# A change to a kernel

A Trainium2 kernel in raw Bass. Each change is traced through the code before it is run; then its result is given, and at the end why.

## The inputs

From the reference program:

~~~python
kernel_name = 'mk_conv_preact_d2_conv_nchw256_r4_9e6244'
_drawn_inputs = setup_inputs
def setup_inputs(seed: int=0):
    np.random.seed(seed)
    _w = jnp.asarray
    def _rec_inputs():
        import jax
        import jax.numpy as jnp
        _gk = jax.random.key(seed)
        x = -0.000125 + 0.9999 * jax.random.normal(jax.random.fold_in(_gk, 1), (2, 64, 64, 64), jnp.float32)
        return x
    x = _rec_inputs()
    def _L0_conv_setup():
        import jax, jax.numpy as jnp
        import numpy as np
        B, N, D = (2, 64, 64)
        key = jax.random.key(seed)
        ks = jax.random.split(key, 9)
        s = 1.0 / np.sqrt(D)
        return {'pair_repr': jax.random.normal(ks[0], (B, N, N, D), dtype=jnp.float32), 'Wa': jax.random.uniform(ks[1], (D, D), jnp.float32, -s, s), 'ba': jax.random.uniform(ks[2], (D,), jnp.float32, -s, s), 'Wb': jax.random.uniform(ks[3], (D, D), jnp.float32, -s, s), 'bb': jax.random.uniform(ks[4], (D,), jnp.float32, -s, s), 'Wg': jax.random.uniform(ks[5], (D, D), jnp.float32, -s, s), 'bg': jax.random.uniform(ks[6], (D,), jnp.float32, -s, s), 'Wo': jax.random.uniform(ks[7], (D, D), jnp.float32, -s, s), 'bo': jax.random.uniform(ks[8], (D,), jnp.float32, -s, s)}
    _L0_conv_all = _L0_conv_setup()
    _L0_conv_in = {k: v for k, v in _L0_conv_all.items() if k in ('Wa', 'ba', 'Wb', 'bb', 'Wg', 'bg', 'Wo', 'bo')}
    del _L0_conv_all
    def _L1_conv_setup():
        import jax, jax.numpy as jnp
        import numpy as np
        from jax import lax
        B, C, H, W = (8, 64, 32, 32)
        KS = 4
        key = jax.random.key(seed)
        x = jax.random.normal(key, (B, C, H, W), dtype=jnp.float32)
        k1 = jnp.array([1.0, 3.0, 3.0, 1.0], dtype=jnp.float32)
        k2 = jnp.outer(k1, k1)
        k2 = k2 / k2.sum() * 4.0
        filt = jnp.broadcast_to(k2[None, None, :, :], (C, 1, KS, KS)).astype(jnp.float32)
        return {'x': x, 'filt': filt}
    _L1_conv_all = _L1_conv_setup()
    _L1_conv_in = {k: v for k, v in _L1_conv_all.items() if k in ('filt',)}
    del _L1_conv_all
    return {'x': x, 'L0_conv_Wa': _L0_conv_in['Wa'], 'L0_conv_ba': _L0_conv_in['ba'], 'L0_conv_Wb': _L0_conv_in['Wb'], 'L0_conv_bb': _L0_conv_in['bb'], 'L0_conv_Wg': _L0_conv_in['Wg'], 'L0_conv_bg': _L0_conv_in['bg'], 'L0_conv_Wo': _L0_conv_in['Wo'], 'L0_conv_bo': _L0_conv_in['bo'], 'L1_conv_filt': _L1_conv_in['filt']}
def setup_inputs(seed=0):
    import zlib
    import numpy as np
    out = dict(_drawn_inputs(seed))
    spreads = {}
    factors = {}
    for name, (base, spread) in spreads.items():
        noise = np.random.default_rng([zlib.crc32(name.encode()), seed]).standard_normal(out[name].shape)
        drawn = base * np.exp(spread * noise) if base else spread * noise
        out[name] = jnp.asarray(drawn.astype(out[name].dtype))
    for name, factor in factors.items():
        out[name] = (out[name] * factor).astype(out[name].dtype)
    return out
~~~

## The kernel

This version passes the check below.

~~~python
import numpy as np
import concourse.bass as bass
from concourse import mybir
from contextlib import ExitStack
def shape_constants():
    p = np.arange(128)
    pair = (p % 32) // 2
    ident = np.eye(128, dtype=np.float32)
    average = (pair[:, None] == pair[None, :]).astype(np.float32) / 8
    eighths = np.full((128, 128), 0.125, np.float32)
    select = (pair[:, None] == np.arange(16)[None, :]).astype(np.float32)
    return np.concatenate([ident, average, eighths, select], axis=1)
def preact_pair_mix_blur(nc, x, filt, weights, bias_cols, bias_rows, consts, out):
    fp32 = mybir.dt.float32
    ALU = mybir.AluOpType
    ACT = mybir.ActivationFunctionType
    B, C, H, D = x.shape
    PAIRS = B * C // 2
    WAVES = 4
    WP = PAIRS // WAVES
    GP = 8
    CH = GP // 2
    GROUPS = PAIRS // GP
    Q = 128 // (2 * WP)
    ROWS = H // Q
    SLABS = 2 * WP
    EPS = 1e-5
    x_nat = x.rearrange("b (g t) j d -> (t j) (b g) d", t=2)
    mid = nc.dram_tensor("x1_scratch", (B, C, H, D), fp32, kind="Internal").ap()
    mid_nat = mid.rearrange("b (g t) j d -> (t j) (b g) d", t=2)
    def wave_of(t, w):
        b, h = divmod(w, WAVES // B)
        return t[b, h * SLABS:(h + 1) * SLABS, :, :]
    def slab_view(t, w):
        return wave_of(t, w).rearrange("s (q r) d -> q s (r d)", q=Q)
    ctx = ExitStack()
    with ctx:
        def sb(name, shape):
            return ctx.enter_context(nc.sbuf_tensor(name, shape, fp32))
        def pb(name, shape):
            return ctx.enter_context(nc.psum_tensor(name, shape, fp32))
        def sem(name):
            return ctx.enter_context(nc.semaphore(name))
        const = sb("const", [128, 400])
        ident, average = const[:, 0:128], const[:, 128:256]
        eighths, select = const[:, 256:384], const[:, 384:400]
        wbd = sb("wbd", [128, 4, 128])
        W_A, W_G, W_B, W_O = (wbd[:, n, :] for n in range(4))
        bcol = sb("bcol", [128, 2])
        brow = sb("brow", [128, 2, D])
        ftap = sb("ftap", [128, 2, 16])
        fsum = sb("fsum", [128, 2, 2])
        xslab = sb("xslab", [128, WAVES, ROWS * D])
        xnat = sb("xnat", [128, PAIRS, D])
        xn = sb("xn", [128, PAIRS, D])
        xb = sb("xb", [128, PAIRS, D])
        rt = sb("rt", [128, GROUPS, CH * 128])
        abd = sb("abd", [128, 2, CH, 2, 2, 64])
        bsb = sb("bsb", [128, GROUPS, CH, 128])
        gate = sb("gate", [128, GROUPS, CH * 128])
        zt = sb("zt", [128, GROUPS, CH * 128])
        x1 = sb("x1", [128, PAIRS, D])
        x1s = sb("x1s", [128, 2, ROWS + 1, D])
        y = sb("y", [128, 2, ROWS, D])
        stats = sb("stats", [128, 2, WAVES, 2, 6])
        mv = sb("mv", [128, 2, WAVES, 2])
        mean = sb("mean", [128, 2, WAVES])
        dev = sb("dev", [128, 2, WAVES])
        spread = sb("spread", [128, 2, WAVES])
        veps = sb("veps", [128, 2, WAVES])
        rstd = sb("rstd", [128, 2, WAVES])
        nmr = sb("nmr", [128, 2, WAVES])
        sel = sb("sel", [128, WAVES, 2, WP])
        scal = sb("scal", [128, WAVES, 2, WP])
        coef = sb("coef", [128, 2, 6])
        half = sb("half", [128, WAVES])
        ps_t = pb("ps_t", [128, 512])
        ps_a = pb("ps_a", [128, 512])
        ps_b = pb("ps_b", [128, 512])
        ps_g = pb("ps_g", [128, 512])
        ps_ab = pb("ps_ab", [128, 512])
        ps_o = pb("ps_o", [128, 512])
        ps_s = pb("ps_s", [128, 512])
        const_in, weights_in, filt_in = sem("const_in"), sem("weights_in"), sem("filt_in")
        slab_in = [sem(f"slab_in{w}") for w in range(WAVES)]
        nat_in = [sem(f"nat_in{w}") for w in range(WAVES)]
        mid_out = [sem(f"mid_out{w}") for w in range(WAVES)]
        mid_in = [sem(f"mid_in{w}") for w in range(WAVES)]
        stored = [sem(f"stored{w}") for w in range(WAVES)]
        zeros_set = sem("zeros_set")
        abd_zeroed = sem("abd_zeroed")
        dve_step = sem("dve_step")
        to_stat = sem("to_stat")
        stat_done = sem("stat_done")
        veps_done, rstd_done = sem("veps_done"), sem("rstd_done")
        scal_ready = sem("scal_ready")
        norm_pool, norm_dve, norm_act = sem("norm_pool"), sem("norm_dve"), sem("norm_act")
        xb_ready = sem("xb_ready")
        t_done, rt_ready = sem("t_done"), sem("rt_ready")
        a_done, abd_ready = sem("a_done"), sem("abd_ready")
        b_done, bsb_ready = sem("b_done"), sem("bsb_ready")
        g_done, gate_ready = sem("g_done"), sem("gate_ready")
        ab_done, zt_ready = sem("ab_done"), sem("zt_ready")
        o_done, x1_ready = sem("o_done"), sem("x1_ready")
        coef_ready, base_ready, y_ready = sem("coef_ready"), sem("base_ready"), sem("y_ready")
        block = ctx.enter_context(nc.Block())
        XJOBS = [range(0, 1), range(1, WAVES)]
        job_first = [0, 3] + [6 + 2 * w for w in range(WAVES)]
        POOL0, DVE0, ACT0 = range(0, 3), range(3, 6), range(6, 8)
        @block.sync
        def _(sp):
            for w in range(WAVES):
                sp.dma_start(xslab[:, w, :], slab_view(x, w)).then_inc(slab_in[w], 16)
                sp.dma_start(xnat[:, w * WP:(w + 1) * WP, :],
                             x_nat[:, w * WP:(w + 1) * WP, :]).then_inc(nat_in[w], 16)
            def store(w):
                sp.wait_ge(y_ready, w + 1)
                sp.dma_start(slab_view(out, w),
                             y[:, w % 2, :, :].rearrange("p r d -> p (r d)")).then_inc(stored[w], 16)
            for w in range(WAVES):
                for n in range(2):
                    g = 2 * w + n
                    sp.wait_ge(x1_ready, g + 1)
                    sp.dma_start(mid_nat[:, g * GP:(g + 1) * GP, :],
                                 x1[:, g * GP:(g + 1) * GP, :]).then_inc(mid_out[w], 16)
                    if n == 0 and w >= 2:
                        store(w - 2)
                sp.wait_ge(mid_out[w], 32)
                if w >= 2:
                    sp.wait_ge(y_ready, w - 1)
                rows = wave_of(mid, w)
                for q in range(Q):
                    n = ROWS + 1 if q < Q - 1 else ROWS
                    sp.dma_start(x1s[q * SLABS:(q + 1) * SLABS, w % 2, 0:n, :],
                                 rows[:, q * ROWS:q * ROWS + n, :]).then_inc(mid_in[w], 16)
            for w in range(WAVES - 2, WAVES):
                store(w)
            for w in range(WAVES):
                sp.wait_ge(stored[w], 16)
        @block.gpsimd
        def _(pool):
            nc.gpsimd.memset(wbd[0:64, :, 64:128], 0.0).then_inc(zeros_set, 1)
            pool.wait_ge(zeros_set, 1)
            nc.gpsimd.memset(wbd[64:128, :, 0:64], 0.0).then_inc(zeros_set, 1)
            pool.wait_ge(zeros_set, 2)
            nc.gpsimd.memset(half[:], -0.5).then_inc(zeros_set, 1)
            pool.wait_ge(zeros_set, 3)
            def inverse_root(job, k, ws):
                pool.wait_ge(veps_done, job + 1)
                nc.gpsimd.tensor_tensor(rstd[:, k, ws.start:ws.stop], veps[:, k, ws.start:ws.stop],
                                        half[:, 0:len(ws)], ALU.pow).then_inc(rstd_done, 1)
            def normalise(pairs):
                for p in pairs:
                    w, n = divmod(p, WP)
                    last = nc.gpsimd.tensor_scalar(xn[:, p, :], xnat[:, p, :], scal[:, w, 0, n:n + 1],
                                                   scal[:, w, 1, n:n + 1], ALU.mult, ALU.add)
                last.then_inc(norm_pool, 1)
            def add_bo(g):
                nc.gpsimd.tensor_tensor(
                    xb[:, g * GP:(g + 1) * GP, :], xnat[:, g * GP:(g + 1) * GP, :],
                    brow[:, 1:2, :].broadcast_to([128, GP, D]), ALU.add).then_inc(xb_ready, 1)
            inverse_root(0, 0, XJOBS[0])
            pool.wait_ge(nat_in[0], 16)
            pool.wait_ge(scal_ready, 1)
            normalise(POOL0)
            normalise(range(GP, 2 * GP))
            pool.wait_ge(weights_in, 16 * 6)
            inverse_root(1, 0, XJOBS[1])
            add_bo(0)
            pool.wait_ge(scal_ready, 2)
            for g in range(2, GROUPS):
                if g % 2 == 0:
                    pool.wait_ge(nat_in[g // 2], 16)
                normalise(range(g * GP, (g + 1) * GP))
                add_bo(g - 1)
                if g % 2 == 1 and g >= 5:
                    inverse_root(2 + (g - 5) // 2, 1, range((g - 5) // 2, (g - 5) // 2 + 1))
            add_bo(GROUPS - 1)
            for w in range(2, WAVES):
                inverse_root(2 + w, 1, range(w, w + 1))
        @block.scalar
        def _(act):
            act.dma_start(const[:], consts).then_inc(const_in, 16)
            for h in range(2):
                half_ = slice(64 * h, 64 * h + 64)
                act.dma_start(wbd[half_, :, half_], weights).then_inc(weights_in, 16)
                act.dma_start(bcol[half_, :], bias_cols).then_inc(weights_in, 16)
            for n in range(2):
                act.dma_start(brow[:, n, :], bias_rows[n:n + 1, :].broadcast_to([128, D])).then_inc(weights_in, 16)
            for h in range(2):
                for q in range(Q):
                    act.dma_start(ftap[q * SLABS:(q + 1) * SLABS, h, :],
                                  filt[h * SLABS:(h + 1) * SLABS, :]).then_inc(filt_in, 16)
            act.wait_ge(scal_ready, 1)
            act.wait_ge(nat_in[0], 16)
            for p in ACT0:
                last = nc.scalar.activation(xn[:, p, :], xnat[:, p, :], ACT.Identity,
                                            bias=scal[:, 0, 1, p:p + 1], scale=scal[:, 0, 0, p:p + 1])
            last.then_inc(norm_act, 1)
            def transposed_out(g):
                act.wait_ge(t_done, g + 1)
                nc.scalar.activation(rt[:, g, :], ps_t[:], ACT.Copy).then_inc(rt_ready, 1)
            def a_out(g):
                act.wait_ge(a_done, g + 1)
                if g >= 2:
                    act.wait_ge(ab_done, g - 1)
                src = ps_a[:].rearrange("p (c t j) -> p c t j", c=CH, t=2)
                for p2 in range(2):
                    for i2 in range(2):
                        last = nc.scalar.activation(
                            abd[64 * i2:64 * i2 + 64, g % 2, :, p2, i2, :],
                            src[64 * p2:64 * p2 + 64, :, i2, :], ACT.Identity,
                            bias=bcol[64 * p2:64 * p2 + 64, 0:1])
                last.then_inc(abd_ready, 1)
            def gate_out(g):
                act.wait_ge(g_done, g + 1)
                nc.scalar.activation(gate[:, g, :], ps_g[:], ACT.Sigmoid,
                                     bias=bcol[:, 1:2]).then_inc(gate_ready, 1)
            def filter_base(w):
                act.wait_ge(coef_ready, w + 1)
                if w >= 2:
                    act.wait_ge(stored[w - 2], 16)
                nc.scalar.activation(y[:, w % 2, :, :], x1s[:, w % 2, 0:ROWS, :], ACT.Identity,
                                     bias=coef[:, w % 2, 4:5], scale=coef[:, w % 2, 0:1]).then_inc(base_ready, 1)
            act.wait_ge(weights_in, 16 * 6)
            act.wait_ge(abd_zeroed, 1)
            transposed_out(0)
            for g in range(GROUPS):
                a_out(g)
                gate_out(g)
                if g + 1 < GROUPS:
                    transposed_out(g + 1)
                if g >= 4 and g % 2 == 0:
                    filter_base((g - 4) // 2)
            for w in range(WAVES - 2, WAVES):
                filter_base(w)
        @block.vector
        def _(dve):
            steps = [0]
            def link(ins):
                steps[0] += 1
                ins.then_inc(dve_step, 1)
                dve.wait_ge(dve_step, steps[0])
            products = [0]
            def product_done():
                products[0] += 1
                dve.wait_ge(stat_done, products[0])
            def partition_stats(k, w, src):
                for n in range(2):
                    last = nc.vector.bn_stats(stats[:, k, w, n, :], src[:, n * 512:(n + 1) * 512])
                link(last)
                return nc.vector.bn_aggr(mv[:, k, w, :], stats[:, k, w, :, :].rearrange("p a b -> p (a b)"))
            def group_stats(k, ws):
                s = slice(ws.start, ws.stop)
                n = len(ws)
                product_done()
                link(nc.vector.tensor_copy(mean[:, k, s], ps_s[:, 0:n]))
                link(nc.vector.tensor_tensor(dev[:, k, s], mv[:, k, s, 0], mean[:, k, s], ALU.subtract))
                link(nc.vector.tensor_tensor(dev[:, k, s], dev[:, k, s], dev[:, k, s], ALU.mult))
                nc.vector.tensor_tensor(spread[:, k, s], dev[:, k, s], mv[:, k, s, 1], ALU.add).then_inc(to_stat, 1)
                product_done()
                nc.vector.tensor_scalar_add(veps[:, k, s], ps_s[:, 0:n], EPS).then_inc(veps_done, 1)
            def minus_mean_rstd(job, k, ws):
                s = slice(ws.start, ws.stop)
                dve.wait_ge(rstd_done, job + 1)
                link(nc.vector.scalar_tensor_tensor(nmr[:, k, s], mean[:, k, s], -1.0, rstd[:, k, s],
                                                    ALU.mult, ALU.mult))
            def select_pairs(ws):
                for w in ws:
                    nc.vector.tensor_scalar(sel[:, w, 0, :], select, rstd[:, 0, w:w + 1], None, ALU.mult)
                    last = nc.vector.tensor_scalar(sel[:, w, 1, :], select, nmr[:, 0, w:w + 1], None, ALU.mult)
                last.then_inc(to_stat, 1)
            def scalars_out(ws):
                product_done()
                n = len(ws) * 2 * WP
                nc.vector.tensor_copy(scal[:, ws.start:ws.stop, :, :].rearrange("p w k n -> p (w k n)"),
                                      ps_s[:, 0:n]).then_inc(scal_ready, 1)
            def b_out(g):
                dve.wait_ge(b_done, g + 1)
                nc.vector.tensor_tensor(
                    bsb[:, g, :, :].rearrange("p c (t l) -> p (c t) l", t=2),
                    ps_b[:].rearrange("p (n l) -> p n l", l=D),
                    brow[:, 0:1, :].broadcast_to([128, GP, D]), ALU.add).then_inc(bsb_ready, 1)
            def z_out(g):
                dve.wait_ge(gate_ready, g + 1)
                dve.wait_ge(ab_done, g + 1)
                nc.vector.tensor_tensor(zt[:, g, :], ps_ab[:], gate[:, g, :], ALU.mult).then_inc(zt_ready, 1)
            def x1_out(g):
                dve.wait_ge(o_done, g + 1)
                dve.wait_ge(xb_ready, g + 1)
                nc.vector.tensor_tensor(
                    x1[:, g * GP:(g + 1) * GP, :], ps_o[:].rearrange("p (n e) -> p n e", e=D),
                    xb[:, g * GP:(g + 1) * GP, :], ALU.add).then_inc(x1_ready, 1)
            def filter_stats(w):
                dve.wait_ge(mid_in[w], 16 * Q)
                partition_stats(1, w, x1s[:, w % 2, 0:ROWS, :].rearrange("p r d -> p (r d)")).then_inc(to_stat, 1)
            def filter_coefs(w):
                h, r = w % 2, w % 2
                minus_mean_rstd(2 + w, 1, range(w, w + 1))
                nc.vector.tensor_copy(x1s[(Q - 1) * SLABS:128, r, ROWS, :],
                                      mean[(Q - 1) * SLABS:128, 1, w:w + 1].broadcast_to([SLABS, D]))
                nc.vector.tensor_scalar(coef[:, r, 4:6], fsum[:, h, :], nmr[:, 1, w:w + 1], None, ALU.mult)
                taps = ftap[:, h, :].rearrange("p (a b) -> p a b", a=4)[:, 1:4:2, 1:4:2]
                link(nc.vector.tensor_scalar(coef[:, r, 0:4].rearrange("p (a b) -> p a b", a=2), taps,
                                             rstd[:, 1, w:w + 1], None, ALU.mult))
                nc.vector.tensor_scalar_add(coef[:, r, 0:1], coef[:, r, 0:1], 1.0).then_inc(coef_ready, 1)
            def filter_taps(w):
                r = w % 2
                dve.wait_ge(base_ready, w + 1)
                whole, left, edge = y[:, r, :, :], y[:, r, :, 0:D - 1], y[:, r, :, D - 1:D]
                here, below = x1s[:, r, 0:ROWS, :], x1s[:, r, 1:ROWS + 1, :]
                link(nc.vector.scalar_tensor_tensor(left, here[:, :, 1:D], coef[:, r, 1:2], left, ALU.mult, ALU.add))
                link(nc.vector.tensor_scalar(edge, edge, coef[:, r, 5:6], None, ALU.add))
                link(nc.vector.scalar_tensor_tensor(whole, below, coef[:, r, 2:3], whole, ALU.mult, ALU.add))
                nc.vector.scalar_tensor_tensor(left, below[:, :, 1:D], coef[:, r, 3:4], left, ALU.mult,
                                               ALU.add).then_inc(y_ready, 1)
            for r in range(2):
                nc.vector.memset(abd[0:64, r, :, :, 1, :], 0.0)
                last = nc.vector.memset(abd[64:128, r, :, :, 0, :], 0.0)
            last.then_inc(abd_zeroed, 1)
            for job, ws in enumerate(XJOBS[:1]):
                dve.wait_ge(slab_in[0], 16)
                partition_stats(0, 0, xslab[:, 0, :]).then_inc(to_stat, 1)
                group_stats(0, ws)
                minus_mean_rstd(0, 0, ws)
                dve.wait_ge(const_in, 16)
                select_pairs(ws)
                scalars_out(ws)
            dve.wait_ge(dve_step, steps[0])
            dve.wait_ge(scal_ready, 1)
            dve.wait_ge(nat_in[0], 16)
            for p in DVE0:
                last = nc.vector.tensor_scalar(xn[:, p, :], xnat[:, p, :], scal[:, 0, 0, p:p + 1],
                                               scal[:, 0, 1, p:p + 1], ALU.mult, ALU.add)
            last.then_inc(norm_dve, 1)
            for w in XJOBS[1]:
                dve.wait_ge(slab_in[w], 16)
                last = partition_stats(0, w, xslab[:, w, :])
            last.then_inc(to_stat, 1)
            dve.wait_ge(filt_in, 16 * 2 * Q)
            for h in range(2):
                taps = ftap[:, h, :].rearrange("p (a b) -> p a b", a=4)[:, 1:4:2, 1:4:2]
                nc.vector.tensor_reduce(fsum[:, h, 0:1], taps, mybir.AxisListType.XY, ALU.add)
                link(nc.vector.tensor_reduce(fsum[:, h, 1:2], taps[:, :, 1:2], mybir.AxisListType.XY, ALU.add))
                link(nc.vector.tensor_scalar(fsum[:, h, 1:2], fsum[:, h, 1:2], -1.0, None, ALU.mult))
            dve.wait_ge(weights_in, 16 * 6)
            for g in range(GROUPS + 1):
                if g < GROUPS:
                    b_out(g)
                if g == 0:
                    group_stats(0, XJOBS[1])
                    minus_mean_rstd(1, 0, XJOBS[1])
                    select_pairs(XJOBS[1])
                    scalars_out(XJOBS[1])
                if g >= 1:
                    x1_out(g - 1)
                if g < GROUPS:
                    z_out(g)
                if g >= 3 and g % 2 == 1:
                    filter_stats((g - 3) // 2)
                    group_stats(1, range((g - 3) // 2, (g - 3) // 2 + 1))
                    filter_coefs((g - 3) // 2)
                if g >= 4 and g % 2 == 0:
                    filter_taps((g - 4) // 2)
            for w in range(WAVES - 1, WAVES):
                filter_stats(w)
                group_stats(1, range(w, w + 1))
                filter_coefs(w)
                filter_taps(w)
        @block.tensor
        def _(pe):
            stat = [0]
            def stat_product(lhs, rhs, n):
                stat[0] += 1
                pe.wait_ge(to_stat, stat[0])
                nc.tensor.matmul(ps_s[:, 0:n], lhs, rhs, start=True, stop=True).then_inc(stat_done, 1)
            def transposes(g):
                if g == 0:
                    pe.wait_ge(norm_dve, 1)
                    pe.wait_ge(norm_act, 1)
                pe.wait_ge(norm_pool, g + 1)
                if g >= 1:
                    pe.wait_ge(rt_ready, g)
                for c in range(CH):
                    p = g * GP + 2 * c
                    last = nc.tensor.transpose(ps_t[:, c * 128:(c + 1) * 128],
                                               xn[:, p:p + 2, :].rearrange("p n d -> p (n d)"), ident)
                last.then_inc(t_done, 1)
            def product_a(g):
                pe.wait_ge(rt_ready, g + 1)
                if g >= 1:
                    pe.wait_ge(abd_ready, g)
                nc.tensor.matmul(ps_a[:], W_A, rt[:, g, :], start=True, stop=True).then_inc(a_done, 1)
            def product_b(g):
                if g >= 1:
                    pe.wait_ge(bsb_ready, g)
                for c in range(CH):
                    last = nc.tensor.matmul(ps_b[:, c * 128:(c + 1) * 128], rt[:, g, c * 128:(c + 1) * 128], W_B,
                                            start=True, stop=True)
                last.then_inc(b_done, 1)
            def product_g(g):
                if g >= 1:
                    pe.wait_ge(gate_ready, g)
                nc.tensor.matmul(ps_g[:], W_G, rt[:, g, :], start=True, stop=True).then_inc(g_done, 1)
            def product_ab(g):
                pe.wait_ge(abd_ready, g + 1)
                pe.wait_ge(bsb_ready, g + 1)
                if g >= 1:
                    pe.wait_ge(zt_ready, g)
                for c in range(CH):
                    for p2 in range(2):
                        last = nc.tensor.matmul(
                            ps_ab[64 * p2:64 * p2 + 64, c * 128:(c + 1) * 128],
                            bsb[:, g, c, 64 * p2:64 * p2 + 64],
                            abd[:, g % 2, c, p2, :, :].rearrange("p t j -> p (t j)"), start=True, stop=True)
                last.then_inc(ab_done, 1)
            def product_o(g):
                pe.wait_ge(zt_ready, g + 1)
                if g >= 1:
                    pe.wait_ge(x1_ready, g)
                for c in range(CH):
                    last = nc.tensor.matmul(ps_o[:, c * 128:(c + 1) * 128], zt[:, g, c * 128:(c + 1) * 128], W_O,
                                            start=True, stop=True)
                last.then_inc(o_done, 1)
            def stats_of(k, ws, part):
                s = slice(ws.start, ws.stop)
                if part == 0:
                    stat_product(average, mv[:, k, s, 0], len(ws))
                elif part == 1:
                    stat_product(average, spread[:, k, s], len(ws))
                else:
                    stat_product(eighths, sel[:, s, :, :].rearrange("p w k n -> p (w k n)"), len(ws) * 2 * WP)
            pe.wait_ge(const_in, 16)
            for part in range(3):
                stats_of(0, XJOBS[0], part)
            transposes(0)
            stats_of(0, XJOBS[1], 0)
            pe.wait_ge(weights_in, 16 * 6)
            pe.wait_ge(zeros_set, 2)
            for g in range(GROUPS + 1):
                w = (g - 3) // 2
                if g < GROUPS:
                    product_a(g)
                    product_b(g)
                    product_g(g)
                if g == 0:
                    stats_of(0, XJOBS[1], 1)
                if g + 1 < GROUPS and g == 0:
                    transposes(g + 1)
                    stats_of(0, XJOBS[1], 2)
                elif g + 1 < GROUPS:
                    transposes(g + 1)
                if g >= 1:
                    product_o(g - 1)
                if g < GROUPS:
                    product_ab(g)
                if g >= 3 and g % 2 == 1:
                    stats_of(1, range(w, w + 1), 0)
                    stats_of(1, range(w, w + 1), 1)
            w = WAVES - 1
            stats_of(1, range(w, w + 1), 0)
            stats_of(1, range(w, w + 1), 1)
_BLUR_TAPS = 16
def kernel(x, L0_conv_Wa, L0_conv_ba, L0_conv_Wb, L0_conv_bb, L0_conv_Wg, L0_conv_bg, L0_conv_Wo, L0_conv_bo,
           L1_conv_filt):
    import concourse.bacc as _bacc
    from concourse.bass_utils import run_bass_kernel_spmd as _run
    c = np.ascontiguousarray
    arrays = {
        "x": c(x),
        "filt": c(np.asarray(L1_conv_filt).reshape(-1, _BLUR_TAPS)),
        "weights": c(np.stack([L0_conv_Wa, L0_conv_Wg, L0_conv_Wb, L0_conv_Wo], axis=1)),
        "bias_cols": c(np.stack([L0_conv_ba, L0_conv_bg], axis=1)),
        "bias_rows": c(np.stack([L0_conv_bb, L0_conv_bo], axis=0)),
        "consts": shape_constants(),
    }
    nc = _bacc.Bacc("TRN2", target_bir_lowering=False, num_devices=1)
    args = [nc.dram_tensor(n, a.shape, mybir.dt.from_np(a.dtype), kind="ExternalInput").ap()
            for n, a in arrays.items()]
    out = nc.dram_tensor("out", arrays["x"].shape, mybir.dt.float32, kind="ExternalOutput").ap()
    preact_pair_mix_blur(nc, *args, out)
    return _run(nc, [arrays], core_ids=[0]).results[0]["out"]
~~~

## The check

Each version is built for the chip and then run in the instruction-level simulator with its race detector on. The run must end, and the outputs must be finite and agree with the reference within bounds. A version can fail by a data race, a semaphore race, a deadlock, NaN or inf, wrong values, a read of memory that it has not written, or a refusal by the build. The simulator fills memory that was never written with NaN and refuses most reads of bytes that still belong to an earlier tile. The race detector takes semaphore waits and drains, with what follows from them, as order. Queue order serves between TensorE's matmuls and transposes, except in the row-tile case below; on another engine it does not order a compute instruction's write after an earlier compute instruction's read, whatever the distance. It also counts as data races, when nothing orders them, two engines on one PSUM bank and 32-partition quadrant, reads included; two matmuls from different row tiles of one tiling mode into one bank and quadrant; and two Pool instructions in which different Q7 cores both read or both write the same 16 partitions, the cores being counted from each operand's start partition. A wait on an engine's compute instruction covers its earlier compute instructions. Most reads of SBUF or PSUM bytes last written under another tensor's name are refused, padding included.

## Change 1, to the kernel above

~~~diff
--- before.py
+++ after.py
@@ -9,8 +9,17 @@
     average = (pair[:, None] == pair[None, :]).astype(np.float32) / 8
     eighths = np.full((128, 128), 0.125, np.float32)
     select = (pair[:, None] == np.arange(16)[None, :]).astype(np.float32)
-    return np.concatenate([ident, average, eighths, select], axis=1)
-def preact_pair_mix_blur(nc, x, filt, weights, bias_cols, bias_rows, consts, out):
+    return [average, eighths, select, ident]
+def parameter_rows(Wa, ba, Wb, bb, Wg, bg, Wo, bo, filt):
+    weights = np.zeros((128, 4, 128), np.float32)
+    for n, m in enumerate((Wa, Wg, Wb, Wo)):
+        weights[:64, n, :64] = m
+        weights[64:, n, 64:] = m
+    cols = np.tile(np.stack([ba, bg], axis=1), (2, 1))
+    rows = np.tile(np.concatenate([bb, bo])[None, :], (128, 1))
+    taps = np.asarray(filt).reshape(2, 32, 16).transpose(1, 0, 2).reshape(32, 32)
+    return [weights.reshape(128, 512), cols, rows, np.tile(taps, (4, 1))]
+def preact_pair_mix_blur(nc, x, params, out):
     fp32 = mybir.dt.float32
     ALU = mybir.AluOpType
     ACT = mybir.ActivationFunctionType
@@ -41,14 +50,14 @@
             return ctx.enter_context(nc.psum_tensor(name, shape, fp32))
         def sem(name):
             return ctx.enter_context(nc.semaphore(name))
-        const = sb("const", [128, 400])
-        ident, average = const[:, 0:128], const[:, 128:256]
-        eighths, select = const[:, 256:384], const[:, 384:400]
-        wbd = sb("wbd", [128, 4, 128])
-        W_A, W_G, W_B, W_O = (wbd[:, n, :] for n in range(4))
-        bcol = sb("bcol", [128, 2])
-        brow = sb("brow", [128, 2, D])
-        ftap = sb("ftap", [128, 2, 16])
+        par = sb("par", [128, params.shape[1]])
+        ends = np.cumsum([0, 128, 128, WP, 128, 4 * 128, 2, 2 * D, 2 * 16]).tolist()
+        average, eighths, select, ident, wbd, bcol, brow, ftap = (
+            par[:, a:b] for a, b in zip(ends, ends[1:]))
+        MASKS = ends[4]
+        W_A, W_G, W_B, W_O = (wbd[:, 128 * n:128 * n + 128] for n in range(4))
+        brow = brow.rearrange("p (n d) -> p n d", n=2)
+        ftap = ftap.rearrange("p (h k) -> p h k", h=2)
         fsum = sb("fsum", [128, 2, 2])
         xslab = sb("xslab", [128, WAVES, ROWS * D])
         xnat = sb("xnat", [128, PAIRS, D])
@@ -70,6 +79,7 @@
         veps = sb("veps", [128, 2, WAVES])
         rstd = sb("rstd", [128, 2, WAVES])
         nmr = sb("nmr", [128, 2, WAVES])
+        warm = sb("warm", [128, 1])
         sel = sb("sel", [128, WAVES, 2, WP])
         scal = sb("scal", [128, WAVES, 2, WP])
         coef = sb("coef", [128, 2, 6])
@@ -81,13 +91,13 @@
         ps_ab = pb("ps_ab", [128, 512])
         ps_o = pb("ps_o", [128, 512])
         ps_s = pb("ps_s", [128, 512])
-        const_in, weights_in, filt_in = sem("const_in"), sem("weights_in"), sem("filt_in")
+        masks_in, params_in = sem("masks_in"), sem("params_in")
         slab_in = [sem(f"slab_in{w}") for w in range(WAVES)]
-        nat_in = [sem(f"nat_in{w}") for w in range(WAVES)]
+        nat_in = [sem(f"nat_in{g}") for g in range(GROUPS)]
         mid_out = [sem(f"mid_out{w}") for w in range(WAVES)]
         mid_in = [sem(f"mid_in{w}") for w in range(WAVES)]
         stored = [sem(f"stored{w}") for w in range(WAVES)]
-        zeros_set = sem("zeros_set")
+        half_set = sem("half_set")
         abd_zeroed = sem("abd_zeroed")
         dve_step = sem("dve_step")
         to_stat = sem("to_stat")
@@ -104,15 +114,24 @@
         o_done, x1_ready = sem("o_done"), sem("x1_ready")
         coef_ready, base_ready, y_ready = sem("coef_ready"), sem("base_ready"), sem("y_ready")
         block = ctx.enter_context(nc.Block())
-        XJOBS = [range(0, 1), range(1, WAVES)]
-        job_first = [0, 3] + [6 + 2 * w for w in range(WAVES)]
+        XJOBS = [range(0, 1), range(1, 2), range(2, WAVES)]
         POOL0, DVE0, ACT0 = range(0, 3), range(3, 6), range(6, 8)
         @block.sync
         def _(sp):
-            for w in range(WAVES):
+            def load_slab(w):
                 sp.dma_start(xslab[:, w, :], slab_view(x, w)).then_inc(slab_in[w], 16)
-                sp.dma_start(xnat[:, w * WP:(w + 1) * WP, :],
-                             x_nat[:, w * WP:(w + 1) * WP, :]).then_inc(nat_in[w], 16)
+            def load_nat(g):
+                sp.dma_start(xnat[:, g * GP:(g + 1) * GP, :],
+                             x_nat[:, g * GP:(g + 1) * GP, :]).then_inc(nat_in[g], 16)
+            load_slab(0)
+            sp.dma_start(par[:, 0:MASKS], params[:, 0:MASKS]).then_inc(masks_in, 16)
+            load_nat(0)
+            load_nat(1)
+            sp.dma_start(par[:, MASKS:], params[:, MASKS:]).then_inc(params_in, 16)
+            for w in range(1, WAVES):
+                load_slab(w)
+                load_nat(2 * w)
+                load_nat(2 * w + 1)
             def store(w):
                 sp.wait_ge(y_ready, w + 1)
                 sp.dma_start(slab_view(out, w),
@@ -139,17 +158,14 @@
                 sp.wait_ge(stored[w], 16)
         @block.gpsimd
         def _(pool):
-            nc.gpsimd.memset(wbd[0:64, :, 64:128], 0.0).then_inc(zeros_set, 1)
-            pool.wait_ge(zeros_set, 1)
-            nc.gpsimd.memset(wbd[64:128, :, 0:64], 0.0).then_inc(zeros_set, 1)
-            pool.wait_ge(zeros_set, 2)
-            nc.gpsimd.memset(half[:], -0.5).then_inc(zeros_set, 1)
-            pool.wait_ge(zeros_set, 3)
+            nc.gpsimd.memset(half[:], -0.5).then_inc(half_set, 1)
+            pool.wait_ge(half_set, 1)
             def inverse_root(job, k, ws):
                 pool.wait_ge(veps_done, job + 1)
                 nc.gpsimd.tensor_tensor(rstd[:, k, ws.start:ws.stop], veps[:, k, ws.start:ws.stop],
                                         half[:, 0:len(ws)], ALU.pow).then_inc(rstd_done, 1)
-            def normalise(pairs):
+            def normalise(g, pairs):
+                pool.wait_ge(nat_in[g], 16)
                 for p in pairs:
                     w, n = divmod(p, WP)
                     last = nc.gpsimd.tensor_scalar(xn[:, p, :], xnat[:, p, :], scal[:, w, 0, n:n + 1],
@@ -160,37 +176,28 @@
                     xb[:, g * GP:(g + 1) * GP, :], xnat[:, g * GP:(g + 1) * GP, :],
                     brow[:, 1:2, :].broadcast_to([128, GP, D]), ALU.add).then_inc(xb_ready, 1)
             inverse_root(0, 0, XJOBS[0])
-            pool.wait_ge(nat_in[0], 16)
             pool.wait_ge(scal_ready, 1)
-            normalise(POOL0)
-            normalise(range(GP, 2 * GP))
-            pool.wait_ge(weights_in, 16 * 6)
+            normalise(0, POOL0)
+            normalise(1, range(GP, 2 * GP))
             inverse_root(1, 0, XJOBS[1])
-            add_bo(0)
-            pool.wait_ge(scal_ready, 2)
-            for g in range(2, GROUPS):
-                if g % 2 == 0:
-                    pool.wait_ge(nat_in[g // 2], 16)
-                normalise(range(g * GP, (g + 1) * GP))
-                add_bo(g - 1)
-                if g % 2 == 1 and g >= 5:
-                    inverse_root(2 + (g - 5) // 2, 1, range((g - 5) // 2, (g - 5) // 2 + 1))
-            add_bo(GROUPS - 1)
+            pool.wait_ge(params_in, 16)
+            for g in range(GROUPS):
+                if g + 2 < GROUPS:
+                    pool.wait_ge(scal_ready, min((g + 2) // 2 + 1, 3))
+                    normalise(g + 2, range((g + 2) * GP, (g + 3) * GP))
+                add_bo(g)
+                if g == 0:
+                    inverse_root(2, 0, XJOBS[2])
+                if g == 4:
+                    inverse_root(3, 1, range(0, 1))
+                if g == 6:
+                    inverse_root(4, 1, range(1, 2))
             for w in range(2, WAVES):
-                inverse_root(2 + w, 1, range(w, w + 1))
+                inverse_root(3 + w, 1, range(w, w + 1))
         @block.scalar
         def _(act):
-            act.dma_start(const[:], consts).then_inc(const_in, 16)
-            for h in range(2):
-                half_ = slice(64 * h, 64 * h + 64)
-                act.dma_start(wbd[half_, :, half_], weights).then_inc(weights_in, 16)
-                act.dma_start(bcol[half_, :], bias_cols).then_inc(weights_in, 16)
-            for n in range(2):
-                act.dma_start(brow[:, n, :], bias_rows[n:n + 1, :].broadcast_to([128, D])).then_inc(weights_in, 16)
-            for h in range(2):
-                for q in range(Q):
-                    act.dma_start(ftap[q * SLABS:(q + 1) * SLABS, h, :],
-                                  filt[h * SLABS:(h + 1) * SLABS, :]).then_inc(filt_in, 16)
+            act.wait_ge(half_set, 1)
+            nc.scalar.activation(warm[:], half[:, 0:1], ACT.Sigmoid)
             act.wait_ge(scal_ready, 1)
             act.wait_ge(nat_in[0], 16)
             for p in ACT0:
@@ -222,16 +229,17 @@
                     act.wait_ge(stored[w - 2], 16)
                 nc.scalar.activation(y[:, w % 2, :, :], x1s[:, w % 2, 0:ROWS, :], ACT.Identity,
                                      bias=coef[:, w % 2, 4:5], scale=coef[:, w % 2, 0:1]).then_inc(base_ready, 1)
-            act.wait_ge(weights_in, 16 * 6)
+            act.wait_ge(params_in, 16)
             act.wait_ge(abd_zeroed, 1)
             transposed_out(0)
-            for g in range(GROUPS):
-                a_out(g)
-                gate_out(g)
+            for g in range(GROUPS + 1):
+                if g >= 5 and g % 2 == 1:
+                    filter_base((g - 5) // 2)
+                if g < GROUPS:
+                    a_out(g)
+                    gate_out(g)
                 if g + 1 < GROUPS:
                     transposed_out(g + 1)
-                if g >= 4 and g % 2 == 0:
-                    filter_base((g - 4) // 2)
             for w in range(WAVES - 2, WAVES):
                 filter_base(w)
         @block.vector
@@ -296,7 +304,7 @@
                 partition_stats(1, w, x1s[:, w % 2, 0:ROWS, :].rearrange("p r d -> p (r d)")).then_inc(to_stat, 1)
             def filter_coefs(w):
                 h, r = w % 2, w % 2
-                minus_mean_rstd(2 + w, 1, range(w, w + 1))
+                minus_mean_rstd(3 + w, 1, range(w, w + 1))
                 nc.vector.tensor_copy(x1s[(Q - 1) * SLABS:128, r, ROWS, :],
                                       mean[(Q - 1) * SLABS:128, 1, w:w + 1].broadcast_to([SLABS, D]))
                 nc.vector.tensor_scalar(coef[:, r, 4:6], fsum[:, h, :], nmr[:, 1, w:w + 1], None, ALU.mult)
@@ -304,69 +312,84 @@
                 link(nc.vector.tensor_scalar(coef[:, r, 0:4].rearrange("p (a b) -> p a b", a=2), taps,
                                              rstd[:, 1, w:w + 1], None, ALU.mult))
                 nc.vector.tensor_scalar_add(coef[:, r, 0:1], coef[:, r, 0:1], 1.0).then_inc(coef_ready, 1)
-            def filter_taps(w):
+            def filter_tap(w, n):
                 r = w % 2
-                dve.wait_ge(base_ready, w + 1)
                 whole, left, edge = y[:, r, :, :], y[:, r, :, 0:D - 1], y[:, r, :, D - 1:D]
                 here, below = x1s[:, r, 0:ROWS, :], x1s[:, r, 1:ROWS + 1, :]
-                link(nc.vector.scalar_tensor_tensor(left, here[:, :, 1:D], coef[:, r, 1:2], left, ALU.mult, ALU.add))
-                link(nc.vector.tensor_scalar(edge, edge, coef[:, r, 5:6], None, ALU.add))
-                link(nc.vector.scalar_tensor_tensor(whole, below, coef[:, r, 2:3], whole, ALU.mult, ALU.add))
-                nc.vector.scalar_tensor_tensor(left, below[:, :, 1:D], coef[:, r, 3:4], left, ALU.mult,
-                                               ALU.add).then_inc(y_ready, 1)
+                if n == 0:
+                    dve.wait_ge(base_ready, w + 1)
+                    link(nc.vector.scalar_tensor_tensor(left, here[:, :, 1:D], coef[:, r, 1:2], left,
+                                                        ALU.mult, ALU.add))
+                elif n == 1:
+                    link(nc.vector.tensor_scalar(edge, edge, coef[:, r, 5:6], None, ALU.add))
+                    link(nc.vector.scalar_tensor_tensor(whole, below, coef[:, r, 2:3], whole, ALU.mult, ALU.add))
+                else:
+                    nc.vector.scalar_tensor_tensor(left, below[:, :, 1:D], coef[:, r, 3:4], left, ALU.mult,
+                                                   ALU.add).then_inc(y_ready, 1)
             for r in range(2):
                 nc.vector.memset(abd[0:64, r, :, :, 1, :], 0.0)
                 last = nc.vector.memset(abd[64:128, r, :, :, 0, :], 0.0)
             last.then_inc(abd_zeroed, 1)
-            for job, ws in enumerate(XJOBS[:1]):
-                dve.wait_ge(slab_in[0], 16)
-                partition_stats(0, 0, xslab[:, 0, :]).then_inc(to_stat, 1)
-                group_stats(0, ws)
-                minus_mean_rstd(0, 0, ws)
-                dve.wait_ge(const_in, 16)
-                select_pairs(ws)
-                scalars_out(ws)
-            dve.wait_ge(dve_step, steps[0])
+            def x_stats(ws):
+                for w in ws:
+                    dve.wait_ge(slab_in[w], 16)
+                    last = partition_stats(0, w, xslab[:, w, :])
+                last.then_inc(to_stat, 1)
+            def x_scalars(job):
+                minus_mean_rstd(job, 0, XJOBS[job])
+                select_pairs(XJOBS[job])
+            x_stats(XJOBS[0])
+            group_stats(0, XJOBS[0])
+            dve.wait_ge(masks_in, 16)
+            x_scalars(0)
+            scalars_out(XJOBS[0])
             dve.wait_ge(scal_ready, 1)
             dve.wait_ge(nat_in[0], 16)
             for p in DVE0:
                 last = nc.vector.tensor_scalar(xn[:, p, :], xnat[:, p, :], scal[:, 0, 0, p:p + 1],
                                                scal[:, 0, 1, p:p + 1], ALU.mult, ALU.add)
             last.then_inc(norm_dve, 1)
-            for w in XJOBS[1]:
-                dve.wait_ge(slab_in[w], 16)
-                last = partition_stats(0, w, xslab[:, w, :])
-            last.then_inc(to_stat, 1)
-            dve.wait_ge(filt_in, 16 * 2 * Q)
+            x_stats(XJOBS[1])
+            dve.wait_ge(params_in, 16)
             for h in range(2):
                 taps = ftap[:, h, :].rearrange("p (a b) -> p a b", a=4)[:, 1:4:2, 1:4:2]
                 nc.vector.tensor_reduce(fsum[:, h, 0:1], taps, mybir.AxisListType.XY, ALU.add)
                 link(nc.vector.tensor_reduce(fsum[:, h, 1:2], taps[:, :, 1:2], mybir.AxisListType.XY, ALU.add))
                 link(nc.vector.tensor_scalar(fsum[:, h, 1:2], fsum[:, h, 1:2], -1.0, None, ALU.mult))
-            dve.wait_ge(weights_in, 16 * 6)
             for g in range(GROUPS + 1):
+                if g == 1:
+                    x_stats(XJOBS[2])
+                if g >= 4 and g % 2 == 0:
+                    filter_stats((g - 4) // 2)
+                if g >= 5 and g % 2 == 1:
+                    filter_tap((g - 5) // 2, 0)
                 if g < GROUPS:
                     b_out(g)
-                if g == 0:
-                    group_stats(0, XJOBS[1])
-                    minus_mean_rstd(1, 0, XJOBS[1])
-                    select_pairs(XJOBS[1])
-                    scalars_out(XJOBS[1])
+                if g <= 1:
+                    group_stats(0, XJOBS[g + 1])
+                if g >= 4 and g % 2 == 0:
+                    group_stats(1, range((g - 4) // 2, (g - 4) // 2 + 1))
+                if g >= 5 and g % 2 == 1:
+                    filter_tap((g - 5) // 2, 1)
                 if g >= 1:
                     x1_out(g - 1)
+                if g <= 1:
+                    x_scalars(g + 1)
+                if g >= 4 and g % 2 == 0:
+                    filter_coefs((g - 4) // 2)
                 if g < GROUPS:
                     z_out(g)
-                if g >= 3 and g % 2 == 1:
-                    filter_stats((g - 3) // 2)
-                    group_stats(1, range((g - 3) // 2, (g - 3) // 2 + 1))
-                    filter_coefs((g - 3) // 2)
-                if g >= 4 and g % 2 == 0:
-                    filter_taps((g - 4) // 2)
-            for w in range(WAVES - 1, WAVES):
-                filter_stats(w)
-                group_stats(1, range(w, w + 1))
-                filter_coefs(w)
-                filter_taps(w)
+                if g <= 1:
+                    scalars_out(XJOBS[g + 1])
+                if g >= 5 and g % 2 == 1:
+                    filter_tap((g - 5) // 2, 2)
+            for w in range(WAVES - 2, WAVES):
+                if w == WAVES - 1:
+                    filter_stats(w)
+                    group_stats(1, range(w, w + 1))
+                    filter_coefs(w)
+                for n in range(3):
+                    filter_tap(w, n)
         @block.tensor
         def _(pe):
             stat = [0]
@@ -430,49 +453,46 @@
                     stat_product(average, spread[:, k, s], len(ws))
                 else:
                     stat_product(eighths, sel[:, s, :, :].rearrange("p w k n -> p (w k n)"), len(ws) * 2 * WP)
-            pe.wait_ge(const_in, 16)
+            pe.wait_ge(masks_in, 16)
             for part in range(3):
                 stats_of(0, XJOBS[0], part)
             transposes(0)
-            stats_of(0, XJOBS[1], 0)
-            pe.wait_ge(weights_in, 16 * 6)
-            pe.wait_ge(zeros_set, 2)
+            pe.wait_ge(params_in, 16)
             for g in range(GROUPS + 1):
-                w = (g - 3) // 2
+                wave = range((g - 4) // 2, (g - 4) // 2 + 1)
                 if g < GROUPS:
                     product_a(g)
                     product_b(g)
                     product_g(g)
-                if g == 0:
-                    stats_of(0, XJOBS[1], 1)
-                if g + 1 < GROUPS and g == 0:
+                if g <= 1:
+                    stats_of(0, XJOBS[g + 1], 0)
+                if g + 1 < GROUPS:
                     transposes(g + 1)
-                    stats_of(0, XJOBS[1], 2)
-                elif g + 1 < GROUPS:
-                    transposes(g + 1)
+                if g <= 1:
+                    stats_of(0, XJOBS[g + 1], 1)
+                if g >= 4 and g % 2 == 0:
+                    stats_of(1, wave, 0)
                 if g >= 1:
                     product_o(g - 1)
+                if g >= 4 and g % 2 == 0:
+                    stats_of(1, wave, 1)
                 if g < GROUPS:
                     product_ab(g)
-                if g >= 3 and g % 2 == 1:
-                    stats_of(1, range(w, w + 1), 0)
-                    stats_of(1, range(w, w + 1), 1)
-            w = WAVES - 1
-            stats_of(1, range(w, w + 1), 0)
-            stats_of(1, range(w, w + 1), 1)
-_BLUR_TAPS = 16
+                if g <= 1:
+                    stats_of(0, XJOBS[g + 1], 2)
+            wave = range(WAVES - 1, WAVES)
+            stats_of(1, wave, 0)
+            stats_of(1, wave, 1)
 def kernel(x, L0_conv_Wa, L0_conv_ba, L0_conv_Wb, L0_conv_bb, L0_conv_Wg, L0_conv_bg, L0_conv_Wo, L0_conv_bo,
            L1_conv_filt):
     import concourse.bacc as _bacc
     from concourse.bass_utils import run_bass_kernel_spmd as _run
     c = np.ascontiguousarray
     arrays = {
-        "x": c(x),
-        "filt": c(np.asarray(L1_conv_filt).reshape(-1, _BLUR_TAPS)),
-        "weights": c(np.stack([L0_conv_Wa, L0_conv_Wg, L0_conv_Wb, L0_conv_Wo], axis=1)),
-        "bias_cols": c(np.stack([L0_conv_ba, L0_conv_bg], axis=1)),
-        "bias_rows": c(np.stack([L0_conv_bb, L0_conv_bo], axis=0)),
-        "consts": shape_constants(),
+        "x": np.ascontiguousarray(x),
+        "params": np.ascontiguousarray(np.concatenate(
+            shape_constants() + parameter_rows(L0_conv_Wa, L0_conv_ba, L0_conv_Wb, L0_conv_bb, L0_conv_Wg,
+                                               L0_conv_bg, L0_conv_Wo, L0_conv_bo, L1_conv_filt), axis=1)),
     }
     nc = _bacc.Bacc("TRN2", target_bir_lowering=False, num_devices=1)
     args = [nc.dram_tensor(n, a.shape, mybir.dt.from_np(a.dtype), kind="ExternalInput").ap()
~~~

### Trace

1. The hunks in order.
 - Host: `shape_constants` returns a list; `parameter_rows` builds block-diagonal weights, bias columns, bias rows and taps; one `params` array replaces five inputs.
 - SBUF: `par` replaces `const`, `wbd`, `bcol`, `brow`, `ftap`; `warm` is new.
 - Semaphores: `masks_in`, `params_in`, `half_set`, and `nat_in` per group. `XJOBS` has three jobs.
 - Sync: new load order.
 - Pool: zero memsets dropped, `normalise(g, ...)` two groups ahead, `inverse_root` jobs renumbered.
 - ACT: loads dropped, a warming Sigmoid, `filter_base` at g=5,7.
 - DVE: `filter_tap` in three parts, `x_stats`/`x_scalars`, reordered loop.
 - PE: stat products moved.

2. Layout of `par`. `ends` is 0,128,256,272,400,912,914,1042,1074. The host lists average 128, eighths 128, select 16, ident 128, so `MASKS` = 400, then 512+2+128+32. Widths agree in order. Weights are stacked Wa, Wg, Wb, Wo, as `W_A, W_G, W_B, W_O` slice them, and zeros off the diagonal come from the host, which replaces both Pool memsets. Taps: row s, column 16h+k holds filter 32h+s, tiled over four q; the old loads put the same value at partition 32q+s. Bias columns repeat per 64 rows, rows are bb then bo. Everything is float32. Values agree.

3. First reads of `par`. Who waits? PE: `pe.wait_ge(masks_in, 16)` before `average` and `ident`, `params_in` before `product_a`. DVE: `masks_in` before `select_pairs`, `params_in` before `fsum` and `b_out`. Pool: `params_in` before `add_bo`. ACT: `params_in` before `a_out`. Each semaphore takes one DMA of 16, so no partial count can satisfy it. Both DMAs write disjoint columns.

4. `warm`: `half` is written by `memset` with `half_set`, and ACT waits for 1. Nobody reads `warm`. Sigmoid of -0.5 is finite; the default bias is a library constant, a form the printed lines do not show elsewhere with Sigmoid, and the operand is a legal SBUF one.

5. Do the stat products line up? DVE raises `to_stat`: job 0 gives 1,2,3; `x_stats(XJOBS[1])` 4; g=0 gives 5 (spread) and 6 (select); g=1 gives 7,8,9; g=4 gives 10,11; g=6 12,13; g=8 14,15; tail 16,17. PE: 1-3 before the loop; g=0: 4, `transposes(1)`, 5, `product_ab(0)`, 6; g=1: 7,8,9; g=4,6,8: pairs; tail pair. Kinds match: mean, spread, selection, then wave mean and spread. Widths are 1, 1, 32 for single-wave jobs and 2, 2, 64 for the last, all within the bank.

6. Reuse of `ps_s`: is each DVE read finished before the next matmul? 5 follows the linked mean copy; 6 is raised by `select_pairs` after the `veps` read; 7 is raised by `x_stats(XJOBS[2])`, which stands after `scalars_out(XJOBS[1])`; 10 likewise after job 2. A wait on an engine's compute instruction covers its earlier compute instructions, so there is no bank conflict here.

7. Deadlock, first trips. PE g=0 product 5 needs DVE past `b_out(0)` (`b_done` 1, issued earlier) and product 4. `x_scalars(1)` needs `rstd_done` 2; Pool's `inverse_root(1)` follows `normalise(1)`, which needs only `nat_in[1]` and `scal_ready` 1. Then 6; `z_out(0)` needs `ab_done` 1, issued before product 6. `scal_ready` becomes 2. Pool g=0 waits `min(2,3)`=2, normalises group 2 (w=1), `add_bo(0)`, then `veps_done` 3. PE g=1 wants `norm_pool` 3: met before that wait. Product 8, `product_o(0)`, then `x1_out(0)` with `xb_ready` 1; `rstd_done` 3; product 9 follows `product_ab(1)`; `scal_ready` 3. Pool g=1 waits 2 for group 3 (w=1), g=2 waits 3 for group 4 (w=2). No cycle.

8. Middle trip g=4. `filter_stats(0)` needs `mid_in[0]` 64, from `x1_ready` 2, set at g=2. PE `transposes(5)` needs `norm_pool` 6, Pool's g=3, before `inverse_root(3)` at g=4. Product 11 follows `product_o(3)`, which needs `zt_ready` 4 and `x1_ready` 3, both from DVE g=3. `minus_mean_rstd(3)` wants `rstd_done` 4, Pool's fourth. ACT `filter_base(0)` opens g=5 on `coef_ready` 1, and DVE g=5 needs `base_ready` 1 only after that. At g=6 Pool waits `veps_done` 5, having already raised `norm_pool` 8 at g=5.

9. Last trips. Sync w=2: `x1_ready` 5, `store(0)` on `y_ready` 1 (g=5), `x1_ready` 6 at g=6, then the reload of x1s slot 0. DVE g=8 takes `filter_stats(2)`, `x1_out(7)`, `filter_coefs(2)`. Sync w=3: `x1_ready` 7 and `y_ready` 2 at DVE g=7, `x1_ready` 8 at g=8, so `mid_in[3]` arrives for the tail. ACT `filter_base(2)` waits `stored[0]`, then base 3. Pool's jobs 5 and 6 meet `veps_done` 6 and 7. The run ends.

10. Does spreading the taps open a DVE hazard? The Trainium skill's Vector page says same-engine read-after-write is unsafe without a wait. Tap 0, the edge add and the whole add each use `link`; tap 2 raises `y_ready`. Coefficients enter through `base_ready`, which follows `coef_ready`. Slot 0 of `coef` is rewritten at g=8; tap 2 of wave 0 at g=5 is covered by links in between, and ACT's read by `base_ready`. x1s slot 0 is reloaded only after `y_ready` 1, whose tap is behind ACT's read. The mean row in x1s is written before the linked coefficient op, so `below` sees it.

11. Removed waits. `dve.wait_ge(dve_step, steps[0])` repeated what `link` had already waited for. In `x_stats` the bn_stats pair is linked before its bn_aggr; `mv` is read after `product_done`, which stands behind `to_stat`. For group 0, `xnat` is guarded by `nat_in[0]` on Pool, ACT and DVE; later groups by `nat_in[g]` in `normalise`, before `add_bo(g)` on the same queue. Pool operands all start at partition 0, so each Q7 core keeps its own partitions.

12. Nothing fails so far. The riskiest new access is the `ps_s` traffic interleaved with the group products, closed by the 1-to-17 count of step 5 and the program order of step 6. Next is split tap work over shared slots, closed by `y_ready` and `link`. The forecast is a pass, with slight doubt left for the warming activation's default bias.

Verdict before the run: it passes the check (chance of passing: 90 in 100).

### Result

The version passed the check.

## Why change 1 passed

A near version deadlocked:

~~~text
DeadlockException: Deadlock detected!
simulate(): machine quiescent with 27 timeline(s) still parked — deadlock:
  core 0 I-128: parked on SemWait { wait: SyncWait { sync_type: semaphore, id: 131, ant_name: Some("veps_done"), wait_mode: sem_ge_imm, wait_value: Some(2), wait_reg: None }, receive_overhead_ns: 35 }
  core 0 I-237: parked on SemWait { wait: SyncWait { sync_type: semaphore, id: 138, ant_name: Some("t_done"), wait_mode: sem_ge_imm, wait_value: Some(2), wait_reg: None }, receive_overhead_ns: 8 }
[cut]
~~~

From that version to this one:

~~~diff
--- before.py
+++ after.py
@@ -179,18 +179,18 @@
             pool.wait_ge(scal_ready, 1)
             normalise(0, POOL0)
+            normalise(1, range(GP, 2 * GP))
             inverse_root(1, 0, XJOBS[1])
-            normalise(1, range(GP, 2 * GP))
             pool.wait_ge(params_in, 16)
-            add_bo(0)
-            for g in range(1, GROUPS):
-                if g == 1:
+            for g in range(GROUPS):
+                if g + 2 < GROUPS:
+                    pool.wait_ge(scal_ready, min((g + 2) // 2 + 1, 3))
+                    normalise(g + 2, range((g + 2) * GP, (g + 3) * GP))
+                add_bo(g)
+                if g == 0:
                     inverse_root(2, 0, XJOBS[2])
-                if g % 2 == 0:
-                    if g >= 4:
-                        inverse_root(3 + (g - 4) // 2, 1, range((g - 4) // 2, (g - 4) // 2 + 1))
-                if g + 1 < GROUPS:
-                    pool.wait_ge(scal_ready, min((g + 1) // 2 + 1, 3))
-                    normalise(g + 1, range((g + 1) * GP, (g + 2) * GP))
-                add_bo(g)
+                if g == 4:
+                    inverse_root(3, 1, range(0, 1))
+                if g == 6:
+                    inverse_root(4, 1, range(1, 2))
             for w in range(2, WAVES):
                 inverse_root(3 + w, 1, range(w, w + 1))
~~~

The weak point is the Pool queue's order against PE's. In trip 0 PE issues `transposes(g + 1)` before `stats_of(0, XJOBS[g + 1], 1)`; `transposes(1)` waits for `norm_pool` 2, and the product after it feeds `veps_done` 2. So Pool must raise `norm_pool` 2 before it waits for `veps_done` 2. The line that ensures it is `normalise(1, range(GP, 2 * GP))`, printed ahead of `inverse_root(1, 0, XJOBS[1])`.

The near version had these two swapped. Its message shows the wait on `veps_done` at 2, which is Pool's in `inverse_root(1, ...)`, and the wait on `t_done` at 2, which is ACT's in `transposed_out(1)`. PE's own wait on `norm_pool` is not among the two entries printed, so its place in the cycle follows from the code.

The near version repeats the fault later (not run): `inverse_root(2, ...)` stands before `normalise(2)`, and job 3 before `normalise(5)`, while PE at g=4 runs `transposes(5)` ahead of products 10 and 11. The passing loop issues `normalise(g + 2, ...)` first, so `norm_pool` 3 precedes the `veps_done` 3 wait and `norm_pool` 7 precedes the `veps_done` 4 wait. The rule comes from the code: a wait must not precede, on its own queue, the increment its producer needs.

On a chip. No chip run of this version is shown, and a pass in the simulator leaves that open.

The trace in hindsight. Step 7 decided it: it puts `normalise(1)` before `inverse_root(1)` and finds `norm_pool` 3 "met before that wait". Step 8 does the same for `norm_pool` 6 and 8. The recounts agree: 17 stat products, `veps_done` up to 7, `mid_in` 64 with Q = 4. Step 12 names `ps_s` as the riskiest access, while the near run shows the Pool order could break. Step 4 left the warming Sigmoid's default bias, a library matter outside the printed lines, as a doubt; the pass settles it for the simulator only.

To carry over. When a change moves work between in-order engine queues, check for each wait that every increment its producer needs, through other engines' queues, is issued ahead of that wait. Here that was each `normalise` ahead of the `inverse_root` whose variance product follows the matching `transposes`.
